# A change to a kernel

A Trainium2 kernel in raw Bass. Each change is traced through the code before it is run; then its result is given, and at the end why.

## The inputs

From the reference program:

~~~python
kernel_name = 'mk_seq_postln_d1_jaxref_r4_e3a5a5'
~~~

The reference program's inputs, by name, type and shape:

~~~text
L0_attn_hidden_states: float32 [4, 512, 1024]
L0_attn_wq: float32 [1024, 1024]
L0_attn_wk: float32 [256, 1024]
L0_attn_wv: float32 [256, 1024]
L0_attn_wo: float32 [1024, 1024]
L0_ffn_gate_w: int32 [1024, 3584]
L0_ffn_gate_z: int32 [8, 3584]
L0_ffn_gate_s: float32 [8, 3584]
L0_ffn_up_w: int32 [1024, 3584]
L0_ffn_up_z: int32 [8, 3584]
L0_ffn_up_s: float32 [8, 3584]
L0_ffn_down_w: int32 [3584, 1024]
L0_ffn_down_z: int32 [28, 1024]
L0_ffn_down_s: float32 [28, 1024]
~~~

## The kernel

This version passes the check below. Parts that the changes do not touch are left out, as marked.

~~~python
from contextlib import ExitStack
import numpy as np
import concourse.bass as bass
from concourse import mybir
F32 = mybir.dt.float32
F16 = mybir.dt.float16
I32 = mybir.dt.int32
ALU = mybir.AluOpType
ACT = mybir.ActivationFunctionType
AX = mybir.AxisListType
P = 128
BATCH, SEQ, HID = 4, 512, 1024
TOK = BATCH * SEQ
HEADS, KV_HEADS = 32, 8
HD = HID // HEADS
PER_KV = HEADS // KV_HEADS
KV = KV_HEADS * HD
QKV = HID + 2 * KV
KT = HID // P
SEQ_TILES = SEQ // P
CHUNK = 16
BLOCK_CHUNKS = P // CHUNK
N_CHUNKS = SEQ // CHUNK
TOP = 8
INNER = 3584
IC = 256
MLP_CHUNKS = INNER // IC
UNITS = 12
UW = 512
EPS = 1e-5
W_SCALE = 256.0
X1_SCALE = 16.0
MASKED = -30000.0
TAKEN = 3.0e38
TAKEN_OVER = 1.0e38
PARTS = ((0, 0), (0, 1), (1, 0))
X_CREDIT = 8
PROJ_READ_CREDIT = 2
S_CREDIT = 3
ST_CREDIT = 37
EXP_CREDIT = 2
ONE = 1
EDGE_CREDIT = 2
W_SLOTS = 3
STAGE_DMAS = 12
STAGE_COUNT = 16 * STAGE_DMAS
def hold(eng, passed):
    eng.sem_inc(passed, 1)
def host_constants():
    inv = (np.float32(1.0) / np.float32(10000.0) ** (np.arange(0, HD, 2, dtype=np.float32) / np.float32(HD))).astype(np.float32)
    freq = np.arange(SEQ, dtype=np.float32)[:, None] * inv[None, :]
    both = np.concatenate([freq, freq], axis=1).T
    sign = np.where(np.arange(HD) < HD // 2, -1.0, 1.0)[:, None].astype(np.float32)
    unscale = np.float32(1.0 / W_SCALE)
    cos = np.tile(np.cos(both) * unscale, (PER_KV, 1))
    sin = np.tile(np.sin(both) * sign * unscale, (PER_KV, 1))
# ... lines 57 to 74 left out
def attention(nc, xT, x, wqkvT, woT, rotary, const16, const32, x1):
    with ExitStack() as ctx:
        sb = lambda name, shape, dt: ctx.enter_context(nc.sbuf_tensor(name, shape, dt))
        sem = lambda name: ctx.enter_context(nc.semaphore(name))
        wqkv = [sb(f"wqkv{p}", [P, KT, QKV], F16) for p in range(2)]
        wo = [sb(f"wo{p}", [P, KT, HID], F16) for p in range(2)]
# ... lines 81 to 87 left out
        ot = [sb(f"ot{p}", [P, KV_HEADS, SEQ], F16) for p in range(2)]
# ... lines 89 to 115 left out
        bank = [ctx.enter_context(nc.psum_tensor(f"bank{i}", [P, 512], F32)) for i in range(8)]
# ... lines 117 to 119 left out
        ident = c16[:, 0:P]
# ... lines 121 to 127 left out
        w_lo = sem("w_lo")
# ... lines 129 to 131 left out
        proj_done = sem("proj_done")
# ... lines 133 to 151 left out
        ot_done = sem("ot_done")
# ... lines 153 to 160 left out
        def batches(eng, body):
            with eng.Fori(0, BATCH - 1) as b:
                body(b, True)
            body(BATCH - 1, False)
        K0, Q0, Q1, K1, V0, Q2, HEAD = 0, 1, 2, 3, 4, 8, 9
        BODY_QUERIES = KV_HEADS - 3
        PROJ = HEAD + BODY_QUERIES + 2 * SEQ_TILES
        ROPES = 10
        QUERY_ROPE = (1, 2, 4, 5, 6, 7, 8, 9)
        HEAD_ROPE = {K0: 0, Q0: 1, Q1: 2, K1: 3, Q2: 4}
        def body_tiles(b):
            return b * PROJ + HEAD
        def next_head(b):
            return body_tiles(b) + BODY_QUERIES
        def head_bank(i, first):
            return bank[5] if (i % 2 == 0 if first else i < V0 or i % 2 == 1) else bank[3]
        def output_bank(n):
            return bank[5] if n % 2 == 0 else bank[3]
        BESIDE_OUTPUT = {0: (0, 1, 2), 2: (3, 4, 5), 3: (6, 7, 8), 5: (9, 10)}
        S_UNITS = [(0, range(4)), (1, range(2)), (1, range(2, 4))] + [(i, range(j, j + 1)) for i in (2, 3) for j in range(4)]
        GROUP_S = len(S_UNITS)
        PIECES = (((0, 0),), ((0, 1), (384, 3)), ((0, 2),))
        PIECE_AT, PIECE_N = (0, 512, 1024), (512, 512, 256)
        KEY_AT = (0, 512, 1024, 512 + 384)
        GROUP_ST = PER_KV * len(PIECES)
        def x_tile(kt):
            return xin[:, kt, :] if kt < 4 else y[:, (kt - 4) // 2, (kt % 2) * SEQ:(kt % 2 + 1) * SEQ]
        block = ctx.enter_context(nc.Block())
        @block.sync
        def _(sp):
# ... lines 191 to 195 left out
            def load_x(b):
                sp.wait_ge(x_lo, b * KT + KT)
                hold(sp, passed)
                for kt in range(KT):
                    sp.dma_start(x_tile(kt), xT[b, kt * P:(kt + 1) * P, :]).then_inc(x_loaded[kt], 16)
# ... lines 201 to 220 left out
            def send_first(b, first):
                send(b, 0, None, 0, first)
                send(b, 1, 0, None)
                send(b, 2, 1, None)
            def send_second(b, first):
                send(b, 3, None, 1, first)
                send(b, 4, 2, None)
            send_first(0, True)
            send_second(0, True)
            def batch(b, more):
# ... lines 231 to 247 left out
                for t in range(SEQ_TILES):
                    s = t % 2
                    sp.wait_ge(y_done, b * SEQ_TILES + t + 1)
                    hold(sp, passed)
                    sp.dma_start(x1[b, t * P:(t + 1) * P, :], y[:, s, :]).then_inc(y_stored[s], 16)
# ... lines 253 to 260 left out
        def _(pool):
            pool.sem_inc(st_done, ST_CREDIT)
            pool.sem_inc(bias_turned, ONE)
            pool.sem_inc(pv_done, ONE)
            pool.sem_inc(ot_done, ONE)
            pool.sem_inc(edge_done, EDGE_CREDIT)
            for s in range(2):
                pool.sem_inc(stage_sent[s], STAGE_COUNT)
                pool.sem_inc(y_stored[s], 16)
            nc.gpsimd.memset(power[:, :], -0.5).then_inc(pool_set, 1)
            nc.gpsimd.memset(ones[:, :], 1.0).then_inc(pool_set, 1)
            nc.gpsimd.memset(zero[:, :], 0.0).then_inc(pool_set, 1)
            nc.gpsimd.memset(bias[:, :, :, :], 0.0).then_inc(pool_set, 1)
            pool.wait_ge(pool_set, 4)
            def rotate(b, n, tile):
                pool.wait_ge(proj_read, tile + 1 + PROJ_READ_CREDIT)
                nc.gpsimd.tensor_tensor(r_sin[:, :], r_sin[:, :], rot[:, 1, :], ALU.mult).then_inc(sin_done, 1)
                pool.wait_ge(sin_done, b * ROPES + n + 1)
                nc.gpsimd.tensor_tensor(r_out[:, :], r_cos[:, :], r_sin[:, :], ALU.add).then_inc(rotated, 1)
                pool.wait_ge(rot_hi, b * ROPES + n + 1)
                nc.gpsimd.tensor_tensor(stage[:, n % 2, 1, :], r_out[:, :], stage[:, n % 2, 0, :], ALU.subtract).then_inc(stage_full, 1)
            def edges(b, g, i):
                pool.wait_ge(edge_ready, b * (2 * KV_HEADS) + 2 * g + i - 1)
                pool.wait_ge(st_done, b * (KV_HEADS * GROUP_ST) + (g - 1) * GROUP_ST + ST_CREDIT)
                nc.gpsimd.tensor_tensor(edge_diag[:, g % 2, i - 2, :, :], ident.unsqueeze(1).broadcast_to([P, PER_KV, P]),
                                        edge[:, i % 2, :].unsqueeze(2).broadcast_to([P, PER_KV, P]), ALU.mult).then_inc(edge_done, 1)
            for i in (K0, Q0, Q1, K1, Q2):
                rotate(0, HEAD_ROPE[i], i)
            for i in (2, 3):
                edges(0, 0, i)
            def batch(b, more):
                def low(g):
                    pool.wait_ge(o_done, b * KV_HEADS + g + 1)
                    nc.gpsimd.tensor_tensor(ot[1][:, g, :], o_norm[:, :], ot[0][:, g, :], ALU.subtract).then_inc(ot_done, 1)
                def norm_power(t):
                    s = t % 2
                    pool.wait_ge(var_done, b * SEQ_TILES + t + 1)
                    nc.gpsimd.tensor_tensor(rstd[:, s:s + 1], var_eps[:, s:s + 1], power[:, :], ALU.pow).then_inc(rstd_done, 1)
                for g in range(KV_HEADS):
                    if g:
                        low(g - 1)
                    if g + 1 < KV_HEADS:
                        for i in (2, 3):
                            edges(b, g + 1, i)
                    if g < BODY_QUERIES:
                        rotate(b, QUERY_ROPE[g + 3], body_tiles(b) + g)
                    elif more:
                        i = (K0, Q0, Q1)[g - BODY_QUERIES]
                        rotate(b + 1, HEAD_ROPE[i], next_head(b) + i)
                if more:
                    rotate(b + 1, HEAD_ROPE[K1], next_head(b) + K1)
                low(KV_HEADS - 1)
                if more:
                    rotate(b + 1, HEAD_ROPE[Q2], next_head(b) + Q2)
                for t in range(SEQ_TILES):
                    norm_power(t)
                    if more and t < 2:
                        edges(b + 1, 0, t + 2)
            batches(pool, batch)
        @block.scalar
        def _(act):
            def split_x(b):
                for kt in range(KT):
                    act.wait_ge(x_loaded[kt], b * 16 + 16)
                    nc.scalar.activation(xs[0][:, kt, :], x_tile(kt), ACT.Copy).then_inc(x_hi, 1)
            act.sem_inc(exp_done, EXP_CREDIT)
            split_x(0)
            for u in range(2 * KT):
                kt, s = u % KT, u % W_SLOTS
                w16 = wqkv[0] if u < KT else wo[0]
                act.wait_ge(w_loaded[s], 16 * (u // W_SLOTS + 1))
                nc.scalar.activation(w16[:, kt, :], w_in[:, s * QKV:s * QKV + w16.shape[2]], ACT.Copy, scale=W_SCALE).then_inc(w_hi, 1)
            def rotated_hi(b, n):
                act.wait_ge(rotated, b * ROPES + n + 1)
                act.wait_ge(stage_sent[n % 2], b * (ROPES // 2 * STAGE_COUNT) + (n // 2 + 1) * STAGE_COUNT)
                nc.scalar.activation(stage[:, n % 2, 0, :], r_out[:, :], ACT.Copy).then_inc(rot_hi, 1)
            for n in range(5):
                rotated_hi(0, n)
            def batch(b, more):
                for g in range(KV_HEADS):
                    slot = g % 4
                    act.wait_ge(bias_turned, b * (2 * KV_HEADS) + 2 * g + 1 + ONE)
                    nc.scalar.activation(q_stack[96:128, slot, 0:2, :], bias_t[0][96:128, :].rearrange("p (j n) -> p j n", j=2),
                                         ACT.Copy).then_inc(bias_in_a, 1)
                    act.wait_ge(pv_done, b * KV_HEADS + g + ONE)
                    for j in range(PER_KV):
                        for k in range(len(PIECES)):
                            u = j * len(PIECES) + k
                            act.wait_ge(st_done, b * (KV_HEADS * GROUP_ST) + g * GROUP_ST + u + 1 + ST_CREDIT)
                            nc.scalar.activation(probs[:, j, PIECE_AT[k]:PIECE_AT[k] + PIECE_N[k]], st_bank[u % 2][:, 0:PIECE_N[k]],
                                                 ACT.Exp, scale=float(HD) ** -0.5).then_inc(exp_done, 1)
                    if g < BODY_QUERIES:
                        rotated_hi(b, QUERY_ROPE[g + 3])
                    elif more:
                        rotated_hi(b + 1, g - BODY_QUERIES)
                    if more and g == BODY_QUERIES - 1:
                        act.wait_ge(proj_done, next_head(b))
                        split_x(b + 1)
                if more:
                    rotated_hi(b + 1, HEAD_ROPE[K1])
                    rotated_hi(b + 1, HEAD_ROPE[Q2])
            batches(act, batch)
        @block.tensor
        def _(pe):
            def product(out, lhs, rhs, n):
                def one(i):
                    kt, (a, c) = i // 3, PARTS[i % 3]
                    return nc.tensor.matmul(out, lhs(a, kt), rhs(c, kt), start=(i == 0), stop=(i == 3 * KT - 1))
                return [lambda i=i: one(i) for i in range(n)]
            pe.wait_ge(const_in, 48)
            pe.wait_ge(indicator_in, 16 * KV_HEADS)
            pe.wait_ge(pool_set, 4)
            pe.wait_ge(w_lo, KT)
            def proj_room(tile, back):
                pe.wait_ge(proj_read, tile - back + 1 + PROJ_READ_CREDIT)
            def column_tile(to, c):
                return product(to[:, :], lambda a, kt: wqkv[a][:, kt, c * P:(c + 1) * P], lambda a, kt: xs[a][:, kt, :], 3 * KT)
            def head_tile(i, first):
                to = head_bank(i, first)
                if V0 <= i < V0 + SEQ_TILES:
                    t = i - V0
                    return product(to[:, 0:KV], lambda a, kt: xs[a][:, kt, t * P:(t + 1) * P],
                                   lambda a, kt: wqkv[a][:, kt, HID + KV:QKV], 3 * KT)
                return column_tile(to, {K0: KT, K1: KT + 1, Q0: 0, Q1: 1, Q2: 2}[i])
            def scores(b, g, u):
                i, heads = S_UNITS[u]
                pe.wait_ge(s_read, b * (KV_HEADS * GROUP_S) + g * GROUP_S + u + (S_CREDIT if g == 0 and u == 0 else 1))
                n, out = P * (i + 1), s_bank[(g * GROUP_S + u) % 3]
                for k, j in enumerate(heads):
                    nc.tensor.matmul(out[:, k * n:(k + 1) * n], q_stack[0:96, g % 4, j, P * i:n], k_stack[0:96, g, 0:n],
                                     start=(k == 0), stop=True, skip_group_check=True)
                    last = nc.tensor.matmul(out[:, (k + 1) * n - P:(k + 1) * n], ident, causal_qk, start=False, stop=True,
                                            skip_group_check=True)
                last.then_inc(s_done, 1)
            def begin_scores(b, g):
                for n in ((0, 1) if g == 0 else (QUERY_ROPE[g],)):
                    pe.wait_ge(stage_sent[n % 2], b * (ROPES // 2 * STAGE_COUNT) + (n // 2 + 2) * STAGE_COUNT)
            def run(passes, tile, back, beside=(), every=4, b=None):
                beside = list(beside)
                proj_room(tile, back)
                for k, f in enumerate(passes):
                    last = f()
                    if k == len(passes) - 1:
                        last.then_inc(proj_done, 1)
                    if k % every == every - 1 and beside:
                        scores(b, 0, beside.pop(0))
# ... lines 407 to 413 left out
            def batch(b, more):
                def values(g):
                    calls = []
                    for kb in range(SEQ_TILES):
                        for bank_, lhs in ((o_bank, v[:, kb, HD * g:HD * (g + 1)]), (sum_bank, ones[:, :])):
                            def one(kb=kb, bank_=bank_, lhs=lhs):
                                for j in range(PER_KV):
                                    last = nc.tensor.matmul(bank_[32 * j:32 * j + 32, P * kb:SEQ], lhs,
                                                            probs[:, j, KEY_AT[kb]:KEY_AT[kb] + SEQ - P * kb],
                                                            start=(kb == 0), stop=True, skip_group_check=True)
                                return last
                            calls.append(one)
                    return calls
                def scores_by_key(g, j, k):
                    u = j * len(PIECES) + k
                    pe.wait_ge(exp_done, b * (KV_HEADS * GROUP_ST) + g * GROUP_ST + u - 1 + EXP_CREDIT)
                    out = st_bank[u % 2]
                    for at, kb in PIECES[k]:
                        nc.tensor.matmul(out[:, at:at + SEQ - P * kb], k_stack[:, g, P * kb:P * (kb + 1)],
                                         q_stack[:, g % 4, j, P * kb:SEQ], start=(at == 0), stop=True, skip_group_check=True)
                        last = nc.tensor.matmul(out[:, at:at + P], ident, causal_kq, start=False, stop=True, skip_group_check=True)
                        if kb in (1, 2):
                            last = nc.tensor.matmul(out[:, at + P:at + 2 * P], same_chunk, edge_diag[:, g % 2, kb - 1, j, :],
                                                    start=False, stop=True, skip_group_check=True)
                    last.then_inc(st_done, 1)
                def begin_values(g):
                    pe.wait_ge(exp_done, b * (KV_HEADS * GROUP_ST) + (g + 1) * GROUP_ST + EXP_CREDIT)
                    pe.wait_ge(o_read, b * KV_HEADS + g + ONE)
                for g in range(KV_HEADS):
                    if g < BODY_QUERIES:
# ... lines 444 to 451 left out
                    def scores_ahead(n):
                        for _ in range(n):
                            if ahead:
                                u = ahead.pop(0)
                                if u == 0:
                                    begin_scores(b, g + 1)
                                scores(b, g + 1, u)
                    scores_ahead(2)
                    pe.wait_ge(bias_done, b * (KV_HEADS * SEQ_TILES) + SEQ_TILES * (g + 1))
                    pe.wait_ge(exp_done, b * (KV_HEADS * GROUP_ST) + g * GROUP_ST + EXP_CREDIT)
                    if g == 0:
                        pe.wait_ge(proj_read, body_tiles(b) + PROJ_READ_CREDIT)
                    for k in range(2):
                        for jj in range(2):
                            for i in range(SEQ_TILES):
                                at = jj * SEQ + i * P
                                last = nc.tensor.transpose(bias_t[k][96:128, at:at + P], bias[:, i, 2 * k + jj, :], ident)
                        last.then_inc(bias_turned, 1)
                    if value:
                        begin_values(g - 1)
                        for n, f in enumerate(value):
                            last = f()
                            if n == len(value) - 1:
                                last.then_inc(pv_done, 1)
                            if n in (3, 7):
                                scores_ahead(1)
# ... lines 478 to 483 left out
                        proj_room(tile, 1)
                    for u in range(GROUP_ST):
                        scores_by_key(g, *divmod(u, len(PIECES)))
                        for f in project[2 * u:2 * u + 2]:
                            last = f()
                        if project and u == GROUP_ST - 1:
                            last.then_inc(proj_done, 1)
                        if u % 3 != 2:
                            scores_ahead(1)
                    scores_ahead(GROUP_S)
                if more:
                    run(head_tile(K1, False), next_head(b) + K1, 1)
                begin_values(KV_HEADS - 1)
                for f in values(KV_HEADS - 1):
                    last = f()
                last.then_inc(pv_done, 1)
                if more:
                    for i in range(V0, HEAD):
                        run(head_tile(i, False), next_head(b) + i, 2)
                    begin_scores(b + 1, 0)
                pe.wait_ge(w_lo, 2 * KT)
                pe.wait_ge(ot_done, b * KV_HEADS + KV_HEADS + ONE)
                outputs = next_head(b) + (HEAD if more else 0)
                for n in range(2 * SEQ_TILES):
                    t, h = divmod(n, 2)
                    run(product(output_bank(n)[:, :], lambda a, kt: ot[a][:, kt, t * P:(t + 1) * P],
                                lambda a, kt: wo[a][:, kt, h * 512:(h + 1) * 512], 3 * KT),
                        outputs + n, 1 if n == 0 else 2, BESIDE_OUTPUT.get(n, ()) if more else (), 6, b + 1)
            batches(pe, batch)
        @block.vector
        def _(dve):
            def split_x(b):
                for kt in range(KT):
                    dve.wait_ge(x_hi, b * KT + kt + 1)
                    nc.vector.tensor_tensor(xs[1][:, kt, :], x_tile(kt), xs[0][:, kt, :], ALU.subtract).then_inc(x_lo, 1)
            dve.sem_inc(x_lo, X_CREDIT)
            split_x(0)
            for u in range(2 * KT):
                kt, s = u % KT, u % W_SLOTS
                w16 = wqkv if u < KT else wo
                w32 = w_in[:, s * QKV:s * QKV + w16[0].shape[2]]
                dve.wait_ge(w_hi, u + 1)
                nc.vector.scalar_tensor_tensor(out=w16[1][:, kt, :], in0=w32, scalar=W_SCALE, in1=w16[0][:, kt, :],
                                               op0=ALU.mult, op1=ALU.subtract).then_inc(w_lo, 1)
            dve.sem_inc(proj_read, PROJ_READ_CREDIT)
            dve.sem_inc(s_read, S_CREDIT)
# ... lines 530 to 533 left out
            def step(ins):
                steps[0] += 1
                ins.then_inc(dve_step, 1)
            def stepped():
                dve.wait_ge(dve_step, steps[1] + steps[0])
            def rotate(b, n, number, from_bank):
                tile = from_bank[:, :]
                dve.wait_ge(proj_done, number + 1)
                if not (isinstance(b, int) and b * ROPES + n == 0):
                    dve.wait_ge(rotated, b * ROPES + n)
                nc.vector.tensor_tensor(r_cos[:, :], tile, rot[:, 0, :], ALU.mult)
                nc.vector.stream_shuffle(out=r_sin[:, :], in_=tile, mask=[(i + HD // 2) % HD for i in range(HD)]).then_inc(proj_read, 1)
            def row_tile(b, g, i):
# ... lines 547 to 581 left out
                if i == 0:
                    dve.wait_ge(bias_turned, b * (2 * KV_HEADS) + 2 * g + ONE)
                nc.vector.tensor_tensor(bias[:, i, :, 0:n], source, row_max, ALU.subtract).then_inc(bias_done, 1)
            def normalise(b, g):
                dve.wait_ge(pv_done, b * KV_HEADS + g + 1 + ONE)
                step(nc.vector.transpose(sum_turned[:, :], sum_bank[:, :]))
                stepped()
# ... lines 589 to 591 left out
                stepped()
                dve.wait_ge(ot_done, b * KV_HEADS + g + ONE)
                nc.vector.tensor_tensor(o_norm[:, :], o_bank[:, :], row_inv[:, :], ALU.mult).then_inc(o_read, 1)
                dve.wait_ge(o_read, b * KV_HEADS + g + 1 + ONE)
                if g == 0:
                    dve.wait_ge(proj_done, body_tiles(b))
                nc.vector.tensor_copy(ot[0][:, g, :], o_norm[:, :]).then_inc(o_done, 1)
            def take_values(b, t, number, from_bank):
                dve.wait_ge(proj_done, number + 1)
                if t == 0:
                    dve.wait_ge(pv_done, b * KV_HEADS + ONE)
                nc.vector.tensor_copy(v[:, t, :], from_bank[:, 0:KV]).then_inc(proj_read, 1)
            for i in (K0, Q0, Q1, K1):
# ... lines 605 to 613 left out
            def batch(b, more):
                steps[0], steps[1] = 0, b * DVE_STEPS + DVE_GROUP_STEPS
                for g in range(KV_HEADS):
                    ahead = g + 1 < KV_HEADS
                    if ahead:
                        row_tile(b, g + 1, 0)
                    dve.wait_ge(bias_turned, b * (2 * KV_HEADS) + 2 * g + 2 + ONE)
                    nc.vector.tensor_copy(q_stack[96:128, g % 4, 2:4, :], bias_t[1][96:128, :].rearrange("p (j n) -> p j n", j=2)).then_inc(bias_in_d, 1)
                    if more and g == BODY_QUERIES:
# ... lines 623 to 643 left out
                def add_residual(t):
                    s = t % 2
                    dve.wait_ge(y_loaded[s], b * 32 + 16 * (t // 2 + 1))
                    for h in range(2):
                        n = 2 * t + h
                        half = y[:, s, h * 512:(h + 1) * 512]
                        dve.wait_ge(proj_done, outputs + n + 1)
                        nc.vector.scalar_tensor_tensor(out=half, in0=output_bank(n)[:, :], scalar=1.0 / (W_SCALE * W_SCALE), in1=half,
                                                       op0=ALU.mult, op1=ALU.add).then_inc(proj_read, 1)
                        dve.wait_ge(proj_read, outputs + n + 1 + PROJ_READ_CREDIT)
                        step(nc.vector.bn_stats(stats[:, s, h, :], half))
                    stepped()
# ... lines 656 to 659 left out
                def norm(t):
                    s = t % 2
                    dve.wait_ge(rstd_done, b * SEQ_TILES + t + 1)
                    nc.vector.tensor_scalar(y[:, s, :], y[:, s, :], mean_var[:, s, 0:1], rstd[:, s:s + 1], ALU.subtract,
                                            ALU.mult).then_inc(y_done, 1)
                if more:
                    row_tile(b + 1, 0, 0)
# ... lines 667 to 681 left out
DVE_GROUP_STEPS = 4 * 1 + 2 * 2
DVE_STEPS = KV_HEADS * DVE_GROUP_STEPS + KV_HEADS * 3 + SEQ_TILES * 3
def mlp(nc, x1, w_units, z_units, s_units, ident32, out):
    with ExitStack() as ctx:
        sb = lambda name, shape, dt: ctx.enter_context(nc.sbuf_tensor(name, shape, dt))
        sem = lambda name: ctx.enter_context(nc.semaphore(name))
        TILES = TOK // P
        TT = TOK // 512
        x1s = [sb(f"x1s{p}", [P, KT, TOK], F16) for p in range(2)]
        acc = sb("acc", [P, TILES, HID], F32)
        wset = [[sb(f"wset{s}{p}", [P, UNITS, UW], F16) for p in range(2)] for s in range(2)]
        w_raw = sb("w_raw", [P, 2, UW], I32)
        rows = sb("rows", [P, UW], F32)
        z_all = sb("z_all", [P, 2, UW], I32)
        s_all = sb("s_all", [P, 2, UW], F32)
        silu = sb("silu", [P, 2, 512], F32)
        hidden = sb("hidden", [P, 2, 512], F32)
        hs = [sb(f"hs{p}", [P, 2, 2, 512], F16) for p in range(2)]
        ident = hidden[:, 0, 0:P]
        stats = sb("stats2", [P, 4, 2, 6], F32)
        mean_var = sb("mean_var2", [P, 4, 2], F32)
        var_eps = sb("var_eps2", [P, 4], F32)
        rstd = sb("rstd2", [P, 4], F32)
        power = sb("power2", [P, 4], F32)
        bank = [ctx.enter_context(nc.psum_tensor(f"mbank{i}", [P, 512], F32)) for i in range(8)]
        gate_bank, up_bank, down_bank = bank[0:4:2], bank[1:4:2], bank[4:8]
        ident_in = sem("ident_in")
        acc_in = [sem(f"acc_in{k}") for k in range(TT)]
        turned = sem("turned")
        turned_hi = sem("turned_hi")
        turned_read = sem("turned_read")
# ... lines 713 to 723 left out
        down_done = sem("down_done")
        acc_done = sem("acc_done")
# ... lines 726 to 728 left out
        out_done = sem("out_done")
        stored = sem("stored")
        power_set = sem("power_set")
        passed = sem("passed2")
        DOWN_CREDIT = 33
        TILE_DOWNS = 8
        CHUNK_DOWNS = TT * TILE_DOWNS
        GLUS = 2 * TT
        PAIRS = MLP_CHUNKS // 2
        x1_rows = x1.rearrange("b (t p) h -> p (b t) h", p=P)
        out_rows = out.rearrange("b (t p) h -> p (b t) h", p=P)
        def pairs(eng, body):
            with eng.Fori(0, PAIRS - 1) as i:
                body(i * 2, 0, True)
                body(i * 2 + 1, 1, True)
            body(MLP_CHUNKS - 2, 0, True)
            body(MLP_CHUNKS - 1, 1, False)
        ORDER = (("glu", 0), ("glu", 1), ("down", 0), ("glu", 2), ("down", 1), ("glu", 3), ("down", 2), ("down", 3))
        BEHIND = {("glu", 0): (0, 1), ("glu", 1): (2, 3), ("down", 0): (4,), ("glu", 2): (5, 6), ("down", 1): (7,),
                  ("glu", 3): (8, 9), ("down", 2): (10,), ("down", 3): (11,)}
        block = ctx.enter_context(nc.Block())
        @block.sync
        def _(sp):
            def load_unit(c, k):
                s = k % 2
                sp.wait_ge(unit_lo, c * UNITS + k + 1)
                hold(sp, passed)
                sp.dma_start(w_raw[:, s, :], w_units[c, k]).then_inc(unit_in[s], 16)
                sp.dma_start(rows[64 * s:64 * s + 1, :], z_units[c, k:k + 1, :].bitcast(F32)).then_inc(unit_in[s], 16)
                sp.dma_start(rows[64 * s + 32:64 * s + 33, :], s_units[c, k:k + 1, :]).then_inc(unit_in[s], 16)
            sp.dma_start(ident, ident32).then_inc(ident_in, 16)
            for k in range(TT):
                sp.dma_start(acc[:, 4 * k:4 * k + 4, :], x1_rows[:, 4 * k:4 * k + 4, :]).then_inc(acc_in[k], 16)
            with sp.Fori(0, MLP_CHUNKS) as c:
                for k in range(UNITS):
                    load_unit(c, k)
            for t in range(TILES):
                sp.wait_ge(out_done, t + 1)
                sp.dma_start(out_rows[:, t, :], acc[:, t, :]).then_inc(stored, 16)
            sp.wait_ge(stored, 16 * TILES)
        @block.gpsimd
        def _(pool):
            pool.sem_inc(down_done, DOWN_CREDIT)
            nc.gpsimd.memset(power[:, :], -0.5).then_inc(power_set, 1)
            with pool.Fori(0, MLP_CHUNKS) as c:
                for k in range(UNITS):
                    s = k % 2
                    pool.wait_ge(unit_in[s], c * (48 * UNITS // 2) + 48 * (k // 2 + 1))
                    pool.wait_ge(scaled, c * UNITS + k + 1)
                    hold(pool, passed)
                    nc.gpsimd.partition_broadcast(z_all[:, s, :], rows[64 * s:64 * s + 1, :].bitcast(I32), channels=P).then_inc(spread, 1)
                    nc.gpsimd.partition_broadcast(s_all[:, s, :], rows[64 * s + 32:64 * s + 33, :], channels=P).then_inc(spread, 1)
            pool.wait_ge(power_set, 1)
            for k in range(TT):
                pool.wait_ge(var_done, k + 1)
                nc.gpsimd.tensor_tensor(rstd[:, :], var_eps[:, :], power[:, :], ALU.pow).then_inc(rstd_done, 1)
        @block.scalar
        def _(act):
            act.sem_inc(glu_done, 2)
            def unit_high(c, s, k):
                if k == 0:
                    act.wait_ge(down_done, c * CHUNK_DOWNS + 1)
                act.wait_ge(scaled, c * UNITS + k + 1 + 2)
                nc.scalar.activation(wset[s][0][:, k, :], w_raw[:, k % 2, :].bitcast(F32), ACT.Copy).then_inc(unit_hi, 1)
            for k in range(UNITS):
                unit_high(0, 0, k)
            for r in range(2 * TILES):
                t, h = divmod(r, 2)
                act.wait_ge(turned, r + 1)
                nc.scalar.activation(x1s[0][:, 4 * h:4 * h + 4, t * P:(t + 1) * P], down_bank[r % 4][:, :].rearrange("p (k t) -> p k t", k=4),
                                     ACT.Copy, scale=X1_SCALE).then_inc(turned_hi, 1)
            def chunk(c, s, more):
                for kind, tt in ORDER:
                    behind = BEHIND[kind, tt] if more else ()
                    if kind == "glu":
                        for j in range(2):
                            n = 2 * tt + j
                            act.wait_ge(gu_done, c * GLUS + n + 1)
                            act.wait_ge(glu_done, c * GLUS + n + 1)
                            nc.scalar.activation(silu[:, j, :], gate_bank[j][:, :], ACT.Silu, scale=1.0 / (W_SCALE * X1_SCALE)).then_inc(silu_done, 1)
                            act.wait_ge(glu_done, c * GLUS + n + 1 + 2)
                            act.wait_ge(down_done, c * CHUNK_DOWNS + TILE_DOWNS * (tt - 1) + DOWN_CREDIT)
                            nc.scalar.activation(hs[0][:, tt % 2, j, :], hidden[:, j, :], ACT.Copy).then_inc(h_hi, 1)
                            if behind:
                                unit_high(c + 1, 1 - s, behind[j])
                    elif behind:
                        unit_high(c + 1, 1 - s, behind[0])
            pairs(act, chunk)
        @block.tensor
        def _(pe):
            pe.wait_ge(ident_in, 16)
            for r in range(2 * TILES):
                t, h = divmod(r, 2)
                if r % 8 == 0:
                    pe.wait_ge(acc_in[r // 8], 16)
                if r >= 4:
                    pe.wait_ge(turned_read, r - 3)
                for k in range(4):
                    last = nc.tensor.transpose(down_bank[r % 4][:, k * P:(k + 1) * P], acc[:, t, (4 * h + k) * P:(4 * h + k + 1) * P], ident)
                last.then_inc(turned, 1)
            pe.wait_ge(turned_read, 2 * TILES)
            def chunk(c, s, more):
                for kind, tt in ORDER:
                    if kind == "glu":
                        for j in range(2):
                            n = 2 * tt + j
                            if n == 0:
                                pe.wait_ge(unit_lo, c * UNITS + 8 + 2)
                            pe.wait_ge(glu_done, c * GLUS + n + 1)
                            for first, to in ((0, gate_bank), (4, up_bank)):
                                for i in range(3 * KT):
                                    kt, (a, x) = i // 3, PARTS[i % 3]
                                    last = nc.tensor.matmul(to[j][:, :], wset[s][a][:, first + kt // 2, (kt % 2) * IC + j * P:(kt % 2) * IC + (j + 1) * P],
                                                            x1s[x][:, kt, 512 * tt:512 * (tt + 1)], start=(i == 0), stop=(i == 3 * KT - 1))
                            last.then_inc(gu_done, 1)
                    else:
                        if tt == 0:
                            pe.wait_ge(unit_lo, c * UNITS + UNITS + 2)
                        pe.wait_ge(h_lo, c * GLUS + 2 * tt + 2)
                        for m in range(TILE_DOWNS):
                            tl, h = divmod(m, 2)
                            pe.wait_ge(acc_done, c * CHUNK_DOWNS + TILE_DOWNS * tt + m + 1)
                            for i in range(6):
                                j, (a, w) = i // 3, PARTS[i % 3]
                                last = nc.tensor.matmul(down_bank[m % 4][:, :], hs[a][:, tt % 2, j, tl * P:(tl + 1) * P],
                                                        wset[s][w][:, 8 + 2 * j + h, :], start=(i == 0), stop=(i == 5))
                            last.then_inc(down_done, 1)
            pairs(pe, chunk)
        @block.vector
        def _(dve):
            dve.sem_inc(unit_lo, 2)
            dve.sem_inc(scaled, 2)
            dve.sem_inc(acc_done, 4)
            def unit_scale(c, k):
                s = k % 2
                raw, w = w_raw[:, s, :], w_raw[:, s, :].bitcast(F32)
                dve.wait_ge(spread, c * (2 * UNITS) + 2 * k + 2)
                dve.wait_ge(unit_in[s], c * (48 * UNITS // 2) + 48 * (k // 2 + 1))
                nc.vector.tensor_tensor(w, raw, z_all[:, s, :], ALU.subtract).then_inc(centred, 1)
                dve.wait_ge(centred, c * UNITS + k + 1)
                nc.vector.scalar_tensor_tensor(out=w, in0=w, scalar=W_SCALE, in1=s_all[:, s, :], op0=ALU.mult, op1=ALU.mult).then_inc(scaled, 1)
            def unit_low(c, s, k):
                dve.wait_ge(unit_hi, c * UNITS + k + 1)
                nc.vector.tensor_tensor(wset[s][1][:, k, :], w_raw[:, k % 2, :].bitcast(F32), wset[s][0][:, k, :], ALU.subtract).then_inc(unit_lo, 1)
            for k in range(UNITS):
                unit_scale(0, k)
                if k:
                    unit_low(0, 0, k - 1)
            unit_low(0, 0, UNITS - 1)
            for r in range(2 * TILES):
                t, h = divmod(r, 2)
                dve.wait_ge(turned_hi, r + 1)
                nc.vector.scalar_tensor_tensor(out=x1s[1][:, 4 * h:4 * h + 4, t * P:(t + 1) * P],
                                               in0=down_bank[r % 4][:, :].rearrange("p (k t) -> p k t", k=4), scalar=X1_SCALE,
                                               in1=x1s[0][:, 4 * h:4 * h + 4, t * P:(t + 1) * P], op0=ALU.mult,
                                               op1=ALU.subtract).then_inc(turned_read, 1)
            def chunk(c, s, more):
                for kind, tt in ORDER:
                    behind = BEHIND[kind, tt] if more else ()
                    if kind == "glu":
                        for j in range(2):
                            n = 2 * tt + j
                            dve.wait_ge(silu_done, c * GLUS + n + 1)
                            nc.vector.scalar_tensor_tensor(out=hidden[:, j, :], in0=up_bank[j][:, :], scalar=1.0 / (W_SCALE * X1_SCALE),
                                                           in1=silu[:, j, :], op0=ALU.mult, op1=ALU.mult).then_inc(glu_done, 1)
                            if behind:
                                unit_scale(c + 1, behind[j])
                            dve.wait_ge(h_hi, c * GLUS + n + 1)
                            nc.vector.tensor_tensor(hs[1][:, tt % 2, j, :], hidden[:, j, :], hs[0][:, tt % 2, j, :],
                                                    ALU.subtract).then_inc(h_lo, 1)
                            if behind:
                                unit_low(c + 1, 1 - s, behind[j])
                    else:
                        for m in range(TILE_DOWNS):
                            tl, h = divmod(m, 2)
                            part = acc[:, 4 * tt + tl, 512 * h:512 * (h + 1)]
                            dve.wait_ge(down_done, c * CHUNK_DOWNS + TILE_DOWNS * tt + m + 1 + DOWN_CREDIT)
                            nc.vector.scalar_tensor_tensor(out=part, in0=down_bank[m % 4][:, :], scalar=1.0 / W_SCALE, in1=part,
                                                           op0=ALU.mult, op1=ALU.add).then_inc(acc_done, 1)
                            if behind and m == 2:
                                unit_scale(c + 1, behind[0])
                            if behind and m == 5:
                                unit_low(c + 1, 1 - s, behind[0])
                        if not more:
                            norm(c, tt)
            def norm(c, tt):
                dve.wait_ge(acc_done, c * CHUNK_DOWNS + TILE_DOWNS * (tt + 1) + 4)
                for t in range(4):
                    for h in range(2):
                        nc.vector.bn_stats(stats[:, t, h, :], acc[:, 4 * tt + t, 512 * h:512 * (h + 1)]).then_inc(stats_done, 1)
                dve.wait_ge(stats_done, 16 * tt + 8)
                for t in range(4):
                    nc.vector.bn_aggr(mean_var[:, t, :], stats[:, t, :, :].rearrange("p a b -> p (a b)")).then_inc(stats_done, 2)
                dve.wait_ge(stats_done, 16 * tt + 16)
                nc.vector.tensor_scalar(var_eps[:, :], mean_var[:, :, 1], EPS, None, ALU.add).then_inc(var_done, 1)
                dve.wait_ge(rstd_done, tt + 1)
                for t in range(4):
                    nc.vector.tensor_scalar(acc[:, 4 * tt + t, :], acc[:, 4 * tt + t, :], mean_var[:, t, 0:1], rstd[:, t:t + 1],
                                            ALU.subtract, ALU.mult).then_inc(out_done, 1)
            pairs(dve, chunk)
_OUT = ((BATCH, SEQ, HID), "float32")
def kernel(**inputs):
# ... lines 931 to 935 left out
    def wide(w):
        return w.reshape(4, 2, P, MLP_CHUNKS, IC).transpose(3, 0, 2, 1, 4).reshape(MLP_CHUNKS, 4, P, UW)
    def wide_rows(z):
        return z.reshape(4, 2, MLP_CHUNKS, IC).transpose(2, 0, 1, 3).reshape(MLP_CHUNKS, 4, UW)
    def tall(w):
        return w.reshape(MLP_CHUNKS, 2, P, 2, UW).transpose(0, 1, 3, 2, 4).reshape(MLP_CHUNKS, 4, P, UW)
    def tall_rows(z):
        return z.reshape(MLP_CHUNKS, 4, UW)
# ... lines 944 to 960 left out
    d_in = {k: nc.dram_tensor(k, a.shape, mybir.dt.from_np(a.dtype), kind="ExternalInput").ap() for k, a in arrays.items()}
    out = nc.dram_tensor("out", _OUT[0], F32, kind="ExternalOutput").ap()
    x1 = nc.dram_tensor("x1", _OUT[0], F32, kind="Internal").ap()
# ... lines 964 to 968 left out
~~~

## The check

Each version is built for the chip and then run in the instruction-level simulator with its race detector on. The run must end, and the outputs must be finite and agree with the reference within bounds. A version can fail by a data race, a semaphore race, a deadlock, NaN or inf, wrong values, a read of memory that it has not written, or a refusal by the build. The simulator fills memory that was never written with NaN and refuses most reads of bytes that still belong to an earlier tile.

## Change 1, to the kernel above

~~~diff
--- before.py
+++ after.py
@@ -493,22 +493,37 @@
                     scores_ahead(GROUP_S)
                 if more:
                     run(head_tile(K1, False), next_head(b) + K1, 1)
+                outputs = next_head(b) + (HEAD if more else 0)
+                def output_passes(n):
+                    t, h = divmod(n, 2)
+                    return product(output_bank(n)[:, :], lambda a, kt: ot[a][:, kt, t * P:(t + 1) * P],
+                                   lambda a, kt: wo[a][:, kt, h * 512:(h + 1) * 512], 3 * KT)
+                early = []
+                pe.wait_ge(w_lo, 2 * KT)
+                if not more:
+                    early = [output_passes(0), output_passes(1)]
+                    proj_room(outputs, 1)
+                    pe.wait_ge(ot_done, b * KV_HEADS + KV_HEADS - 1 + ONE)
+                    for f in early[0][:3 * KT - 3]:
+                        f()
                 begin_values(KV_HEADS - 1)
                 for f in values(KV_HEADS - 1):
                     last = f()
                 last.then_inc(pv_done, 1)
+                if not more:
+                    for f in early[1][:3 * KT - 3]:
+                        f()
                 if more:
                     for i in range(V0, HEAD):
                         run(head_tile(i, False), next_head(b) + i, 2)
                     begin_scores(b + 1, 0)
-                pe.wait_ge(w_lo, 2 * KT)
                 pe.wait_ge(ot_done, b * KV_HEADS + KV_HEADS + ONE)
-                outputs = next_head(b) + (HEAD if more else 0)
-                for n in range(2 * SEQ_TILES):
-                    t, h = divmod(n, 2)
-                    run(product(output_bank(n)[:, :], lambda a, kt: ot[a][:, kt, t * P:(t + 1) * P],
-                                lambda a, kt: wo[a][:, kt, h * 512:(h + 1) * 512], 3 * KT),
-                        outputs + n, 1 if n == 0 else 2, BESIDE_OUTPUT.get(n, ()) if more else (), 6, b + 1)
+                for passes in early:
+                    for f in passes[3 * KT - 3:]:
+                        last = f()
+                    last.then_inc(proj_done, 1)
+                for n in range(len(early), 2 * SEQ_TILES):
+                    run(output_passes(n), outputs + n, 1 if n == 0 else 2, BESIDE_OUTPUT.get(n, ()) if more else (), 6, b + 1)
             batches(pe, batch)
         @block.vector
         def _(dve):
@@ -697,7 +712,7 @@
         silu = sb("silu", [P, 2, 512], F32)
         hidden = sb("hidden", [P, 2, 512], F32)
         hs = [sb(f"hs{p}", [P, 2, 2, 512], F16) for p in range(2)]
-        ident = hidden[:, 0, 0:P]
+        ident = sb("ident", [P, P], F32)[:, :]
         stats = sb("stats2", [P, 4, 2, 6], F32)
         mean_var = sb("mean_var2", [P, 4, 2], F32)
         var_eps = sb("var_eps2", [P, 4], F32)
@@ -738,11 +753,15 @@
         x1_rows = x1.rearrange("b (t p) h -> p (b t) h", p=P)
         out_rows = out.rearrange("b (t p) h -> p (b t) h", p=P)
         def pairs(eng, body):
-            with eng.Fori(0, PAIRS - 1) as i:
+            body(0, 0, True)
+            body(1, 1, True)
+            with eng.Fori(1, PAIRS - 1) as i:
                 body(i * 2, 0, True)
                 body(i * 2 + 1, 1, True)
             body(MLP_CHUNKS - 2, 0, True)
             body(MLP_CHUNKS - 1, 1, False)
+        TURNS = 8
+        TURN_AFTER = {("glu", 0): 1, ("down", 0): 2, ("down", 1): 3}
         ORDER = (("glu", 0), ("glu", 1), ("down", 0), ("glu", 2), ("down", 1), ("glu", 3), ("down", 2), ("down", 3))
         BEHIND = {("glu", 0): (0, 1), ("glu", 1): (2, 3), ("down", 0): (4,), ("glu", 2): (5, 6), ("down", 1): (7,),
                   ("glu", 3): (8, 9), ("down", 2): (10,), ("down", 3): (11,)}
@@ -757,9 +776,12 @@
                 sp.dma_start(rows[64 * s:64 * s + 1, :], z_units[c, k:k + 1, :].bitcast(F32)).then_inc(unit_in[s], 16)
                 sp.dma_start(rows[64 * s + 32:64 * s + 33, :], s_units[c, k:k + 1, :]).then_inc(unit_in[s], 16)
             sp.dma_start(ident, ident32).then_inc(ident_in, 16)
-            for k in range(TT):
-                sp.dma_start(acc[:, 4 * k:4 * k + 4, :], x1_rows[:, 4 * k:4 * k + 4, :]).then_inc(acc_in[k], 16)
-            with sp.Fori(0, MLP_CHUNKS) as c:
+            for k in range(UNITS):
+                load_unit(0, k)
+                if k % 3 == 1:
+                    tt = k // 3
+                    sp.dma_start(acc[:, 4 * tt:4 * tt + 4, :], x1_rows[:, 4 * tt:4 * tt + 4, :]).then_inc(acc_in[tt], 16)
+            with sp.Fori(1, MLP_CHUNKS) as c:
                 for k in range(UNITS):
                     load_unit(c, k)
             for t in range(TILES):
@@ -790,13 +812,15 @@
                     act.wait_ge(down_done, c * CHUNK_DOWNS + 1)
                 act.wait_ge(scaled, c * UNITS + k + 1 + 2)
                 nc.scalar.activation(wset[s][0][:, k, :], w_raw[:, k % 2, :].bitcast(F32), ACT.Copy).then_inc(unit_hi, 1)
+            def turn(tt, k):
+                t, h = 4 * tt + k // 2, k % 2
+                act.wait_ge(turned, tt * TURNS + k + 1)
+                nc.scalar.activation(x1s[0][:, 4 * h:4 * h + 4, t * P:(t + 1) * P], down_bank[k % 4][:, :].rearrange("p (k t) -> p k t", k=4),
+                                     ACT.Copy, scale=X1_SCALE).then_inc(turned_hi, 1)
             for k in range(UNITS):
                 unit_high(0, 0, k)
-            for r in range(2 * TILES):
-                t, h = divmod(r, 2)
-                act.wait_ge(turned, r + 1)
-                nc.scalar.activation(x1s[0][:, 4 * h:4 * h + 4, t * P:(t + 1) * P], down_bank[r % 4][:, :].rearrange("p (k t) -> p k t", k=4),
-                                     ACT.Copy, scale=X1_SCALE).then_inc(turned_hi, 1)
+                if 0 <= k - 2 < TURNS:
+                    turn(0, k - 2)
             def chunk(c, s, more):
                 for kind, tt in ORDER:
                     behind = BEHIND[kind, tt] if more else ()
@@ -813,23 +837,31 @@
                                 unit_high(c + 1, 1 - s, behind[j])
                     elif behind:
                         unit_high(c + 1, 1 - s, behind[0])
+                    if isinstance(c, int) and c == 0 and (kind, tt) in TURN_AFTER:
+                        for k in range(TURNS):
+                            turn(TURN_AFTER[kind, tt], k)
             pairs(act, chunk)
         @block.tensor
         def _(pe):
             pe.wait_ge(ident_in, 16)
-            for r in range(2 * TILES):
-                t, h = divmod(r, 2)
-                if r % 8 == 0:
-                    pe.wait_ge(acc_in[r // 8], 16)
-                if r >= 4:
-                    pe.wait_ge(turned_read, r - 3)
-                for k in range(4):
-                    last = nc.tensor.transpose(down_bank[r % 4][:, k * P:(k + 1) * P], acc[:, t, (4 * h + k) * P:(4 * h + k + 1) * P], ident)
-                last.then_inc(turned, 1)
-            pe.wait_ge(turned_read, 2 * TILES)
+            def turn(tt):
+                pe.wait_ge(acc_in[tt], 16)
+                if tt >= 2:
+                    pe.wait_ge(acc_done, TILE_DOWNS * (tt - 1) + 4)
+                for k in range(TURNS):
+                    t, h = 4 * tt + k // 2, k % 2
+                    if tt * TURNS + k >= 4:
+                        pe.wait_ge(turned_read, tt * TURNS + k - 3)
+                    for q in range(4):
+                        last = nc.tensor.transpose(down_bank[k % 4][:, q * P:(q + 1) * P], acc[:, t, (4 * h + q) * P:(4 * h + q + 1) * P], ident)
+                    last.then_inc(turned, 1)
+            turn(0)
             def chunk(c, s, more):
+                first = isinstance(c, int) and c == 0
                 for kind, tt in ORDER:
                     if kind == "glu":
+                        if first:
+                            pe.wait_ge(turned_read, (tt + 1) * TURNS)
                         for j in range(2):
                             n = 2 * tt + j
                             if n == 0:
@@ -844,6 +876,8 @@
                     else:
                         if tt == 0:
                             pe.wait_ge(unit_lo, c * UNITS + UNITS + 2)
+                        if first:
+                            pe.wait_ge(turned_read, min(tt + 2, TT) * TURNS)
                         pe.wait_ge(h_lo, c * GLUS + 2 * tt + 2)
                         for m in range(TILE_DOWNS):
                             tl, h = divmod(m, 2)
@@ -853,6 +887,8 @@
                                 last = nc.tensor.matmul(down_bank[m % 4][:, :], hs[a][:, tt % 2, j, tl * P:(tl + 1) * P],
                                                         wset[s][w][:, 8 + 2 * j + h, :], start=(i == 0), stop=(i == 5))
                             last.then_inc(down_done, 1)
+                    if first and (kind, tt) in TURN_AFTER:
+                        turn(TURN_AFTER[kind, tt])
             pairs(pe, chunk)
         @block.vector
         def _(dve):
@@ -870,18 +906,20 @@
             def unit_low(c, s, k):
                 dve.wait_ge(unit_hi, c * UNITS + k + 1)
                 nc.vector.tensor_tensor(wset[s][1][:, k, :], w_raw[:, k % 2, :].bitcast(F32), wset[s][0][:, k, :], ALU.subtract).then_inc(unit_lo, 1)
+            def turn(tt, k):
+                t, h = 4 * tt + k // 2, k % 2
+                dve.wait_ge(turned_hi, tt * TURNS + k + 1)
+                nc.vector.scalar_tensor_tensor(out=x1s[1][:, 4 * h:4 * h + 4, t * P:(t + 1) * P],
+                                               in0=down_bank[k % 4][:, :].rearrange("p (k t) -> p k t", k=4), scalar=X1_SCALE,
+                                               in1=x1s[0][:, 4 * h:4 * h + 4, t * P:(t + 1) * P], op0=ALU.mult,
+                                               op1=ALU.subtract).then_inc(turned_read, 1)
             for k in range(UNITS):
                 unit_scale(0, k)
+                if 0 <= k - 3 < TURNS:
+                    turn(0, k - 3)
                 if k:
                     unit_low(0, 0, k - 1)
             unit_low(0, 0, UNITS - 1)
-            for r in range(2 * TILES):
-                t, h = divmod(r, 2)
-                dve.wait_ge(turned_hi, r + 1)
-                nc.vector.scalar_tensor_tensor(out=x1s[1][:, 4 * h:4 * h + 4, t * P:(t + 1) * P],
-                                               in0=down_bank[r % 4][:, :].rearrange("p (k t) -> p k t", k=4), scalar=X1_SCALE,
-                                               in1=x1s[0][:, 4 * h:4 * h + 4, t * P:(t + 1) * P], op0=ALU.mult,
-                                               op1=ALU.subtract).then_inc(turned_read, 1)
             def chunk(c, s, more):
                 for kind, tt in ORDER:
                     behind = BEHIND[kind, tt] if more else ()
@@ -911,6 +949,9 @@
                                 unit_low(c + 1, 1 - s, behind[0])
                         if not more:
                             norm(c, tt)
+                    if isinstance(c, int) and c == 0 and (kind, tt) in TURN_AFTER:
+                        for k in range(TURNS):
+                            turn(TURN_AFTER[kind, tt], k)
             def norm(c, tt):
                 dve.wait_ge(acc_done, c * CHUNK_DOWNS + TILE_DOWNS * (tt + 1) + 4)
                 for t in range(4):
~~~

### Trace

1. Hunks in order.
 - Attention PE: in the last batch, output tiles 0 and 1 (banks 5 and 3) run 21 of their 24 matmuls around `values(7)`; `w_lo`, `ot_done`, `proj_read` and `proj_done` are touched.
 - `ident` gets its own [128,128] F32 buffer.
 - `pairs` peels chunks 0 and 1; `TURNS` and `TURN_AFTER` are new.
 - sp: chunk 0 unit loads interleave with the four `acc` loads.
 - ACT, PE and DVE: the turning of x1 is split into `turn(tt)`, part in the prologue and part inside chunk 0; `turned`, `turned_hi`, `turned_read`, `acc_in`, `acc_done` and banks 4-7 are touched.

2. Does the early first tile read an `ot` slice before it is written? `early[0][:3 * KT - 3]` is 21 calls, so `kt = i // 3` runs 0..6. The wait is `ot_done` at least b*8 + 7 + 1. With credit 1, and one increment per `low(g)`, this means `low(0)`..`low(6)` finished in this batch. `low(g)` itself waits for `o_done`, so `ot[0]` is covered as well. The last three calls (kt = 7) come after `ot_done` at b*8 + 8 + 1. The reads are closed.

3. Is bank 5 free? `proj_room(outputs, 1)` waits for `proj_read` at least outputs + 2, hence every tile up to outputs-1 is read. `outputs` is `next_head(b)` in the last batch, which is `body_tiles + 5`, and the last body rotation is at g = 4, so the value is reachable.

4. Is bank 3 free for `early[1]`? The bank assignments of `st_bank`, `bias_t`, `o_bank` and `sum_bank` are left out. The printed head puts V tile 4 in bank 3 straight after `values(7)`, with `proj_room(tile, 2)` as its only extra wait. `early[1]` stands at the same place, behind the same `begin_values`, which waits for all exps of the group, with the stronger room wait. If bank 3 serves the by-key scores, that exp wait closes it. Bank 5 during exps and values is likewise what `run(head_tile(K1, False), ...)` uses. Nothing printed makes a collision.

5. Do interleaved accumulation groups disturb each other? The Trainium skill's PSUM page limits the clear made by a first matmul to its own bank and quadrants. Bank 5, bank 3 and the value banks are separate, so the open sums survive; the closing matmul has `stop` at i = 23.

6. Counts: the two early tiles increment `proj_done` once each, in order. The loop resumes at n = 2 with back 2: `proj_read` at least outputs + 2 - 2 + 1 + 2 = outputs + 3, so tile 0 was read from bank 5. Correct.

7. Can the new `ot_done` wait deadlock? It precedes `values(7)`. `begin_values(7)` already needs `o_read` from `normalise(6)`. The copy to `ot[0]` follows that multiply directly, and Pool runs `low(6)` first at g = 7. None of these needs `pv_done` of group 7. The early `w_lo` wait depends only on DVE's prologue over w slots. No cycle.

8. Space in bytes per partition: x1s 65536, acc 65536, wset 49152, w_raw 4096, rows 2048, z_all 4096, s_all 4096, silu 4096, hidden 4096, hs 8192, ident 512, stats and small tensors 192+32+16+16+16 = 272. Sum 211728. The skill's SBUF page gives about 208 KiB, leaving about 1,200. It fits. `ident` is written by `ident32`'s DMA and PE waits `ident_in`; chunk 0 may now write `hidden` while later turns read `ident`.

9. `pairs`: chunks 0, 1, then i = 1..5 gives 2..11, then 12 and 13. 14 chunks. The tests `isinstance(c, int) and c == 0` hold only for the first.

10. sp: the acc loads follow k = 1, 4, 7, 10, with tt = 0..3, each once. Unit k needs `unit_lo` at least k+1, i.e. with credit 2, units through k-2 done. The later `Fori(1, MLP_CHUNKS)` continues the counts.

11. Prologue by hand. ACT k = 2: `unit_high(2)` needs `scaled` 5, met by DVE's third scale; then turn(0,0) needs `turned` 1, and PE needs `acc_in[0]`, issued after unit 1. DVE k = 3: scale(3) needs unit 3, loaded once `unit_lo` is 4 (units 0, 1, lowered in trips 1 and 2); turn(0,0) needs `turned_hi` 1; then `unit_low(2)` needs `unit_hi` 3, already issued by ACT before its turn. Middle, k = 6: ACT unit_high(6), turn 4; PE's fifth turn needs `turned_read` 1. Last: ACT turn 7 at k = 9, DVE turn 7 at k = 10. All eight occur.

12. Do turns overwrite live bank data in chunk 0? turn(1) begins after `turned_read` 8, with index 8+k needing 5+k, so the same bank's preceding turn k-4 is read. down 0 waits `turned_read` 16. turn(2) waits `acc_done` 8*1+4 = 12, which is the credit plus all eight downs. down 1 waits 24. turn(3) waits `acc_done` 20; down 2 waits min(4,4)*8 = 32; down 3 also 32. Each handover in both directions is covered.

13. Does each glu read finished x1s? glu tt waits `turned_read` (tt+1)*8: 8, 16, 24, 32. turn 1 is after glu 0, turn 2 after down 0 and before glu 2, turn 3 after down 1 and before glu 3. The DVE increment follows `turned_hi`, so both x1s halves are covered.

14. Is `acc` transposed before being added to? down tt always follows turn(tt) on PE, and DVE adds only after `down_done`. turn(2) reads tiles 8..11 while adds touch 0..3. `acc_in[tt]` is waited by PE first, so DVE's adds are also behind the load.

15. Cross-engine order in chunk 0: all three run turn(tt) after the same ORDER entry. Behind glu 0, ACT's `unit_high(1, 1, 0)` needs `down_done` 33, equal to the credit. DVE scales each next unit before ACT needs it, and lowers it before its own turn. At down 0, scale at m = 2 and low at m = 5 precede turn(2); ACT's unit_high(4) also precedes it. Unit 4 of chunk 1 needs `unit_lo` 17, met after units 0..2 there. No circular wait.

16. Weighing: every count closes. The riskiest new access is turn(2) into banks 4-7 behind the first downs, closed by `pe.wait_ge(acc_done, TILE_DOWNS * (tt - 1) + 4)`; the residual doubt is the unprinted map of bank 3. The forecast is a pass.

Verdict before the run: it passes the check (chance of passing: 88 in 100).

### Result

The version failed with a data race.

~~~text
PsumBankConflict: PSUM bank conflict (core 0): PE WRITE(mbank4) and the earlier DVE READ(mbank4) both use PSUM bank 4, partitions 0-31, and nothing orders them: the earlier instruction is DVE instruction #2036 and engine PE is only synchronized with DVE instructions through #2035.
Prior Instruction I-14322 : DVE TensorScalarPtr wait:S[down_done]>=62 out=[dt.float32@acc_set+14336:[[16384, 128], [1, 512]]] in=[dt.float32@mbank4_set:[[512, 128], [1, 512]], 0.00390625, dt.float32@acc_set+14336:[[16384, 128], [1, 512]]] op0=AluOpType.mult reverse0=False op1=AluOpType.add reverse1=False apply_transpose=False is_tensor_scalar_addr=False is_scalar_tensor_tensor=True is_tensor_tensor_scan=False negate_second_output=False  update:S[acc_done]++1
Current Instruction I-10138 :  PE Matmult wait:S[turned_read]>=5 out=[dt.float32@mbank4_set:[[512, 128], [1, 128]]] in=[dt.float32@ident_set:[[128, 128], [1, 128]], dt.float32@acc_set+4096:[[16384, 128], [1, 128]]] start_tensor_calc=True stop_tensor_calc=True is_transpose=True tile_size=(128, 128) tile_position=(0, 0) 
~~~

## Trying a fix

The PE write waits for `turned_read` 5 and reads `acc` at element 4096, tile 4: `turn(1)`, k = 0. The DVE read waits for `down_done` 62 = 24 + 4 + 1 + 33: chunk 0, down 3, m = 4. So this turn runs after chunk 0. In PE's `chunk`, `for first, to in ((0, gate_bank), (4, up_bank))` rebinds the added flag `first`, which is left at 4, truthy. Chunk 1 therefore turns again after glu 0. PE's last down of chunk 0 needs `acc_done` 32, credit 4 plus 28 reads, so the read at m = 4, the 29th, is unordered. A repair must keep the flag through `chunk`. Renaming the inner variable does so at its only use; ACT and DVE test `c` directly and need nothing.

~~~diff
--- before.py
+++ after.py
@@ -868,8 +868,8 @@
                                 pe.wait_ge(unit_lo, c * UNITS + 8 + 2)
                             pe.wait_ge(glu_done, c * GLUS + n + 1)
-                            for first, to in ((0, gate_bank), (4, up_bank)):
+                            for unit, to in ((0, gate_bank), (4, up_bank)):
                                 for i in range(3 * KT):
                                     kt, (a, x) = i // 3, PARTS[i % 3]
-                                    last = nc.tensor.matmul(to[j][:, :], wset[s][a][:, first + kt // 2, (kt % 2) * IC + j * P:(kt % 2) * IC + (j + 1) * P],
+                                    last = nc.tensor.matmul(to[j][:, :], wset[s][a][:, unit + kt // 2, (kt % 2) * IC + j * P:(kt % 2) * IC + (j + 1) * P],
                                                             x1s[x][:, kt, 512 * tt:512 * (tt + 1)], start=(i == 0), stop=(i == 3 * KT - 1))
                             last.then_inc(gu_done, 1)
~~~

`first` stays True throughout chunk 0 and False afterwards, so PE issues each turn once, matching ACT and DVE. Chunk 1's first down then waits for `acc_done` 33, which is 29 reads after the credit of 4, and covers the named read. The rename changes no wait, count or space in chunk 0. Later chunks return to their former PE sequence. What remains is a fault further on that the stop in chunk 1 hid; the traced counts make that unlikely. Chance of passing: 94 in 100.

The patched version passed the check.

The pass confirms that the rebound `first` caused the reported conflict and that the patched version meets the whole check; it was not run on a chip. The patch cures the fault: the stray turns are no longer emitted, no wait is added, and the early turns in chunk 0 and both attention tiles stay. Renaming the flag instead would serve equally, at more lines. No hunk was tested alone.

## Why change 1 failed

The rule is Python's: a `for` target is an ordinary local name of its function, and it keeps its last value when the loop ends. Before the change PE's `chunk` already used `first` as a loop name, but no flag shared it, and every turn stood in the prologue ahead of `pairs`.

A chip would be harmed too: later stray turns, such as `turn(2)` after chunk 1's down 0, can overwrite sums that DVE has not read (not run). The Trainium skill's PSUM page makes a simultaneous PE write and DVE read of one bank and quadrant a `PSUM_COLLISION` error.

The trace in hindsight. Step 9 went wrong: "The tests `isinstance(c, int) and c == 0` hold only for the first." That is true of the expression, but not of the stored `first` that PE tests after the inner loop has rebound it. ACT and DVE evaluate the expression again at each use; PE reads a stored name. Running one glu of chunk 1 with the value of `first` written down would have shown `turn(1)` emitted.

Steps 12 and 15 ask about chunk 0 only and are right there, since 4 is as true as True, but no step covers the stray turns of later chunks: `turn(2)` in chunk 1 waits for `acc_done` 12, met long before. Step 16's "every count closes" and its forecast of a pass fall with step 9. The space total of 211728 bytes in step 8 and the prologue counts of step 11 stand, and the patched version needed no other repair.

To carry over. When a change adds a flag to a function that emits instructions, search its whole body for loop targets of the same name, and trace the flag's value after those loops in a trip where it should be false.
